# A change to a kernel

A Trainium2 kernel in raw Bass. Each change is traced through the code before it is run; then its result is given, and at the end why.

## The inputs

From the reference program:

~~~python
kernel_name = 'mk_decoder_postln_d1_seqx_r4_5c9d6a'
~~~

The reference program's inputs, by name, type and shape:

~~~text
x: float32 [16, 256, 256]
ctx_1024: float32 [16, 77, 256]
L0_attn_W_qkv: float32 [256, 768]
L0_attn_W_out: float32 [256, 256]
L0_xattn_Wq: float32 [256, 256]
L0_xattn_bq: float32 [256]
L0_xattn_Wk: float32 [256, 256]
L0_xattn_bk: float32 [256]
L0_xattn_Wv: float32 [256, 256]
L0_xattn_bv: float32 [256]
L0_xattn_Wo: float32 [256, 256]
L0_xattn_bo: float32 [256]
L0_ffn_router_w: float32 [256, 14]
L0_ffn_w1: float32 [14, 256, 512]
L0_ffn_b1: float32 [14, 512]
L0_ffn_w2: float32 [14, 512, 256]
L0_ffn_b2: float32 [14, 256]
~~~

## The kernel

This version passes the check below. Parts that the changes do not touch are left out, as marked.

~~~python
from contextlib import ExitStack
import concourse.bass as bass
import numpy as np
from concourse import mybir
P = 128
F32 = mybir.dt.float32
U32 = mybir.dt.uint32
I32 = mybir.dt.int32
ALU = mybir.AluOpType
ACT = mybir.ActivationFunctionType
AX = mybir.AxisListType.X
EPS = 1e-5
class Signal:
    def __init__(self, sem, per, unit=1):
        self.sem, self.per, self.unit = sem, per, unit
    def at(self, b, k=None):
        k = self.per - 1 if k is None else k
        return (b * self.per + (k + 1)) * self.unit
def wait(eng, sig, b, k=None):
    if isinstance(b, int) and b < 0:
        return
    eng.wait_ge(sig.sem, sig.at(b, k))
def decoder_layer(nc, x, ctx_in, w_qkv, w_out, wq, bq, wk, bk, wv, bv, wo, bo, router_w, w1, b1, w2, b2, out):
    B, S, D = x.shape
    K2 = ctx_in.shape[1]
    E, _, F = w1.shape
# ... lines 27 to 31 left out
    KC = D // P
# ... lines 33 to 36 left out
    NT = B * S // P
    TPB = S // P
    NTILE = NT + E - 1
# ... lines 40 to 46 left out
    assert (KC, NSEG, TPB, HH, DH, SEG // 2 * HH) == (2, 2, 2, 8, 16, 512) and 4 * K2 <= 512
# ... lines 48 to 50 left out
    with ExitStack() as top:
# ... lines 52 to 65 left out
        logits = alloc(top, "logits", [P, TPB, E])
        lmax = alloc(top, "lmax", [P, TPB])
        ldif = alloc(top, "ldif", [P, TPB, E])
        lexp = alloc(top, "lexp", [P, TPB, E])
        lsum = alloc(top, "lsum", [P, TPB])
        ismax = alloc(top, "ismax", [P, TPB, E])
        best = alloc(top, "best", [P, TPB])
        onehot = alloc(top, "onehot", [P, RW])
        before = alloc(top, "before", [P, RW])
        rank = alloc(top, "rank", [P, TPB, E])
        place_i = alloc(top, "place_i", [P, TPB], U32)
        member = alloc(top, "member", [P, TPB, 2])
        member_no = member[:].bitcast(U32)[:, :, 0]
        batch_step = alloc(top, "batch_step", [P, TPB], U32)
# ... lines 80 to 91 left out
        plan_i = alloc(top, "plan_i", [P, 2, NTILE], I32)
# ... lines 93 to 100 left out
        with ExitStack() as part1:
# ... lines 102 to 113 left out
            xs = sb1("xs", [P, TPB, D])
            xres = sb1("xres", [P, TPB, D])
# ... lines 116 to 136 left out
            x1 = sb1("x1", [P, TPB, D])
            x1r = sb1("x1r", [P, TPB, D])
            x1T = sb1("x1T", [P, KC, S])
# ... lines 140 to 146 left out
            x2s = sb1("x2s", [P, TPB, D])
            x2T = sb1("x2T", [P, KC, S])
        fill = x2T[:].rearrange("p c s -> p (c s)")
# ... lines 150 to 153 left out
        with ExitStack() as part2:
            def sb2(name, shape, dt=F32):
                return alloc(part2, name, shape, dt)
            slots = sb2("slots", [P, NTILE, 2])
# ... lines 158 to 184 left out
        xres_loaded = signal("xres_loaded", 1, 16)
        ctx_loaded = signal("ctx_loaded", 1, 16)
        experts_loaded = signal("experts_loaded", 2, 16)
        x2_stored = [signal(f"x2_stored{t}", 1, 16) for t in range(TPB)]
        UN = {"a": 2, "x": 4}
        sc_done = {u: signal(f"sc_done_{u}", n) for u, n in UN.items()}
        pT_done = {u: signal(f"pT_done_{u}", n) for u, n in UN.items()}
        pv_done = {u: signal(f"pv_done_{u}", n) for u, n in UN.items()}
# ... lines 193 to 197 left out
        pT_copied = {u: signal(f"pT_copied_{u}", n) for u, n in UN.items()}
        scaled = {u: signal(f"scaled_{u}", n) for u, n in UN.items()}
        o_taken = {u: signal(f"o_taken_{u}", n) for u, n in UN.items()}
        JN = {"xT": 2, "q": 2, "k": 1, "v": 2, "oa": 2, "x1T": 2, "ctxT": 1, "kx": 1, "qx": 2, "vT": 1, "vx": 2, "ox": 2,
              "x2T": 2, "rt": 1, "rk": 1}
        computed = {j: signal(f"computed_{j}", n) for j, n in JN.items()}
        taken = {j: signal(f"taken_{j}", n) for j, n in JN.items()}
        kblk_made = signal("kblk_made", 1)
        kxblk_made = signal("kxblk_made", 1)
        x1r_made = signal("x1r_made", 1)
        stats_done = {n: signal(f"stats_done{n}", 2) for n in (1, 2)}
        mean_done = {n: signal(f"mean_done{n}", 2) for n in (1, 2)}
        eps_added = {n: signal(f"eps_added{n}", 2) for n in (1, 2)}
        rstd_done = {n: signal(f"rstd_done{n}", 2) for n in (1, 2)}
        ln_done = {n: signal(f"ln_done{n}", 2) for n in (1, 2)}
        STAGES = ("max", "less_max", "is_max", "weigh", "first", "count", "onehot", "count_tile", "gate_sum", "gate",
                  "pick", "place")
        routed = signal("routed", len(STAGES))
        gate_exp_done = signal("gate_exp_done", 1)
        token_stepped = signal("token_stepped", 1)
        entered = [signal(f"entered{t}", 1, 16) for t in range(TPB)]
        part1_signals = [routed, gate_exp_done, token_stepped, x_loaded, xres_loaded,
                         ctx_loaded, *x2_stored, kblk_made, kxblk_made, x1r_made]
        for group in (sc_done, pT_done, pv_done, max_done, sub_done, exp_done, sum_done, rec_done, pT_copied,
                      scaled, o_taken, computed, taken, stats_done, mean_done, eps_added, rstd_done, ln_done):
# ... lines 223 to 231 left out
        f_names = ("xgT_done", "xgT_copied", "h_done", "w1_copied_act", "w1_copied_dve",
                   "gelu_done", "y_done",
                   "bias_added", "res_done", "st3_done", "mv3_done", "ve3_done", "rs3_done", "ln3_done")
# ... lines 235 to 244 left out
        JOBS = [
            [("ctxT", 0, 2), ("kx", 0, 2), ("ox", 0, 3), ("vT", 0, 2), ("x1T", 1, 2)],
            [("qx", 0, 2), ("qx", 1, 2), ("vx", 0, 2)],
            [("x2T", 0, 3), ("vx", 1, 2), ("ox", 1, 3)],
            [("oa", 0, 1), ("xT", 0, 0), ("xT", 1, 0)],
            [("k", 0, 0), ("rk", 0, 4), ("oa", 1, 1), ("v", 0, 0), ("q", 0, 0), ("q", 1, 0)],
            [("x2T", 1, 3), ("v", 1, 0), ("x1T", 0, 1), ("rt", 0, 3)],
# ... lines 252 to 299 left out
        def unit_before(n, i, by):
            for back in range(by, 24, by):
                u = unit_at(n - back, i)
                if exists(u[2]):
                    return u[:3]
            return None
        def wait_for(eng, signals, event):
            if event is not None:
                wait(eng, signals[event[0]], event[2], event[1])
# ... lines 309 to 320 left out
        def norm_batch(which, s, i):
            return i - (3 if which == 2 else 1 if s >= 3 else 2)
# ... lines 323 to 339 left out
        def for_tiles(eng, one, extra):
            for j in range(NTILE + extra):
                one(j, j // XR, j % XR)
        def w1_copy(eng, copy, c, name, j, m):
            e = eng.value_load(e_i[0:1, j:j + 1], min_val=0, max_val=E - 1)
            wait(eng, f["h_done"], j - 2)
# ... lines 346 to 350 left out
        def settled(eng):
            eng.sem_inc(carried.sem, 1)
        def sp_iteration(sp, i):
            p, a, c, z = i, i - 1, i - 2, i - 3
            if exists(a):
                wait(sp, taken["oa"], a - 1, 1)
                sp.dma_start(xres[:], x_tiles(a)).then_inc(xres_loaded.sem, 16)
                wait(sp, computed["ctxT"], a - 1)
                sp.dma_start(ctx_s[0:K2, :], row_of(ctx_in, a)).then_inc(ctx_loaded.sem, 16)
            if exists(z):
                sp.wait_ge(ln_done[2].sem, ln_done[2].at(z, 0))
                sp.dma_start(x2_tile(z, 0), x2s[:, 0, :]).then_inc(x2_stored[0].sem, 16)
                sp.wait_ge(ln_done[2].sem, ln_done[2].at(z, 1))
                sp.dma_start(x2_tile(z, 1), x2s[:, 1, :]).then_inc(x2_stored[1].sem, 16)
            if not isinstance(i, int) or i < B - 1:
                sp.wait_ge(computed["xT"].sem, computed["xT"].at(p))
# ... lines 367 to 373 left out
        def x2_tile(b, t):
            v = x2_dram.rearrange("(b t p) d -> b t p d", t=TPB, p=P)
# ... lines 376 to 389 left out
        def _(sp):
# ... lines 391 to 407 left out
            sp.dma_start(flat_lists[:, half:], fill[:, 0:2 * (LIST_ROWS // P) - half]).then_inc(lists_filled.sem, 16)
            for i in range(B + LAST_LAG):
                sp_iteration(sp, i)
                if i < E:
                    load_experts(sp, i)
            sp.wait_ge(plan_ready.sem, 1)
            tail_of_part1(sp)
            for sig in entered:
                sp.wait_ge(sig.sem, sig.at(B - 1))
            def slots_load(j, g, m):
                row = sp.value_load(row_i[0:1, j:j + 1], min_val=0, max_val=LIST_ROWS - P)
                wait_ring(sp, slots_loaded, g, m, XR)
                with nc.allow_non_contiguous_dma("a token's number and weight"):
                    sp.dma_start(slots[:, j], lists[bass.ds(row, P), :]).then_inc(slots_loaded[m].sem, 16)
            def one(j, g, m):
                if j + SLOTS_AHEAD < NTILE:
                    slots_load(j + SLOTS_AHEAD, g + (m + SLOTS_AHEAD) // XR, (m + SLOTS_AHEAD) % XR)
                e = sp.value_load(e_i[0:1, j:j + 1], min_val=0, max_val=E - 1)
                wait(sp, f["bias_added"], j - XR)
                wait_ring(sp, b2_loaded, g, m, XR)
                src = b2[bass.ds(e, 1), :].to_broadcast([P, D])
                sp.dma_start(b2r[:, m, :], src).then_inc(b2_loaded[m].sem, 16)
            for j in range(SLOTS_AHEAD):
                slots_load(j, 0, j)
            for_tiles(sp, one, 0)
        def transpose(dst, src):
            return nc.tensor.transpose(dst, src, ident[:])
        def pe_scores(pe, n, i):
            kind, k, b, par = unit_at(n, i)
            if not exists(b):
# ... lines 438 to 445 stand in the diff
                        last = nc.tensor.matmul(ps_s[:, r, h * RH * KEYS:(h + 1) * RH * KEYS],
# ... lines 447 to 454 stand in the diff
                    last = nc.tensor.matmul(ps_s[:, r, 0:RH * K2], qxT[rows, h, t * P:(t + 1) * P],
                                            kxblk[rows, h].rearrange("p h k -> p (h k)"),
                                            start=True, stop=True)
            last.then_inc(sc_done[kind].sem, 1)
        def pe_probT(pe, n, i):
            kind, k, b, par = unit_at(n, i)
# ... lines 461 to 467 stand in the diff
                last = transpose(ps_t[0:cols, c // 4, (c % 4) * P:(c % 4) * P + P],
                                 prob[:, n % 3, c * P:c * P + cols])
            last.then_inc(pT_done[kind].sem, 1)
        def pe_attend(pe, n, i):
# ... lines 472 to 481 stand in the diff
                        chunk = (r * KC + h) * (RH // 2) + of_row
                        pair = h * (HH // 2) + g
                        last = nc.tensor.matmul(ps_o[32 * g:32 * g + 32, h * P:(h + 1) * P],
# ... lines 485 to 491 stand in the diff
                        c = 2 * g * K2 // P + part
                        rows = LASTROWS if c == CH - 1 else P
                        off = 32 * (g - G0[c])
                        last = nc.tensor.matmul(ps_o[32 * g:32 * g + 32, 0:P], vX[0:rows, c, h, off:off + 32],
                                                probT[0:rows, par, c * P:(c + 1) * P],
                                                start=(part == 0), stop=(part == 1))
            last.then_inc(pv_done[kind].sem, 1)
        def pe_job(pe, n, job, k, b, i):
            dst = bank_of(n)
            wait_for(pe, taken, job_before(n, i))
            def project(lhs, rhs, dst=dst, width=D):
                for c in range(KC):
                    last = nc.tensor.matmul(dst[:, 0:width], lhs(c), rhs(c), start=(c == 0), stop=(c == KC - 1))
                return last
            cols = slice(k * P, (k + 1) * P)
            if job == "xT":
                pe.wait_ge(x_loaded.sem, x_loaded.at(b))
                for c in range(KC):
                    last = transpose(dst[:, c * P:(c + 1) * P], xs[:, k, c * P:(c + 1) * P])
            elif job == "x1T":
                pe.wait_ge(ln_done[1].sem, ln_done[1].at(b, k))
                for c in range(KC):
                    last = transpose(dst[:, c * P:(c + 1) * P], x1[:, k, c * P:(c + 1) * P])
            elif job == "x2T":
                pe.wait_ge(ln_done[2].sem, ln_done[2].at(b, k))
                for c in range(KC):
                    last = transpose(dst[:, c * P:(c + 1) * P], x2s[:, k, c * P:(c + 1) * P])
            elif job == "ctxT":
                pe.wait_ge(ctx_loaded.sem, ctx_loaded.at(b))
# ... lines 521 to 523 left out
            elif job == "q":
                pe.wait_ge(taken["xT"].sem, taken["xT"].at(b))
                last = project(lambda c: wqkv_s[:, c, cols], lambda c: xT[:, c, :])
            elif job == "k":
                pe.wait_ge(taken["xT"].sem, taken["xT"].at(b))
# ... lines 529 to 531 left out
            elif job == "v":
                pe.wait_ge(taken["xT"].sem, taken["xT"].at(b))
# ... lines 534 to 538 left out
            elif job == "oa":
                pe.wait_ge(o_taken["a"].sem, o_taken["a"].at(b, k))
                last = project(lambda c: oTa[:, c, cols], lambda c: wout_s[:, c, :])
            elif job == "qx":
                pe.wait_ge(taken["x1T"].sem, taken["x1T"].at(b))
                last = project(lambda c: wT[:, 0, c, cols], lambda c: x1T[:, c, :])
            elif job == "kx":
                pe.wait_ge(taken["ctxT"].sem, taken["ctxT"].at(b))
# ... lines 547 to 549 left out
            elif job == "vT":
                pe.wait_ge(taken["ctxT"].sem, taken["ctxT"].at(b))
                for h in range(KC):
                    last = project(lambda c: wT[:, 2, c, h * P:(h + 1) * P], lambda c: ctxT[:, c, :], dst[:, h * P:], K2)
            elif job == "vx":
                pe.wait_ge(taken["vT"].sem, taken["vT"].at(b))
                settled(pe)
# ... lines 557 to 564 left out
            elif job == "ox":
                pe.wait_ge(o_taken["x"].sem, o_taken["x"].at(b, 2 * k + 1))
                last = project(lambda c: oTx[:, c, cols], lambda c: wT[:, 3, c, :])
            elif job == "rt":
                pe.wait_ge(taken["x2T"].sem, taken["x2T"].at(b))
                for t in range(TPB):
                    last = project(lambda c: x2T[:, c, t * P:(t + 1) * P], lambda c: router_s[:, c, :],
                                   dst[:, t * RW:], RW)
            elif job == "rk":
                pe.wait_ge(routed.sem, routed.at(b, STAGES.index("count_tile")))
                nc.tensor.matmul(dst[:, 0:RW], tri[:], onehot[:], start=True, stop=False)
                last = nc.tensor.matmul(dst[:, 0:RW], ones[:], before[:], start=False, stop=True)
            last.then_inc(computed[job].sem, 1)
        def pe_weights(pe, s):
            if s == 0:
                pe.wait_ge(square_loaded.sem, square_loaded.at(0))
                pe.wait_ge(w_loaded.sem, 16 * N_LOADS)
                for job in ("xT", "q", "k", "v"):
                    pe.wait_ge(taken[job].sem, taken[job].at(0))
# ... lines 584 to 596 left out
            elif s == 2:
                pe.wait_ge(consts_ready.sem, 1)
                pe.wait_ge(bo_ready.sem, 1)
        def pe_iteration(pe, i):
            for s in range(6):
                for what, job in step_of(PE_ORDER[s], s, i):
                    if what == "scores":
                        pe_scores(pe, s, i)
                    elif what == "probT":
                        pe_probT(pe, s - 2, i)
                    elif what == "attend":
                        pe_attend(pe, s - 3, i)
                    else:
                        pe_job(pe, *job, i)
                if isinstance(i, int) and i == 1:
                    pe_weights(pe, s)
        @block.tensor
        def _(pe):
            pe.wait_ge(ident_made.sem, 1)
            pe.wait_ge(qkv_loaded.sem, qkv_loaded.at(0))
            every_batch(pe, pe_iteration)
            pe.wait_ge(sub_done["x"].sem, sub_done["x"].at(B - 1))
            nc.tensor.matmul(ps_s[:, 0, 0:RW], ones[:], before[:], start=True, stop=False)
            nc.tensor.matmul(ps_s[:, 0, 0:RW], ones[:], onehot[:], start=False, stop=True).then_inc(total_done.sem, 1)
            pe.wait_ge(plan_made.sem, 2)
            for c in range(2):
                last = nc.tensor.matmul(ps_s[:, 1, c * RW:(c + 1) * RW], plan_f[:, c:c + 1].to_broadcast([P, P]),
                                        ident[:, 0:RW], start=True, stop=True)
            last.then_inc(plan_spread.sem, 1)
            pe.wait_ge(plan_ready.sem, 1)
# ... lines 627 to 633 stand in the diff
            def expert_of(j):
                return pe.value_load(e_i[0:1, j:j + 1], min_val=0, max_val=E - 1)
            def one(j, g, m):
                if 1 <= j <= NTILE:
# ... lines 638 to 646 stand in the diff
                                                    w1b[:, m % 2, c, u * P:(u + 1) * P],
                                                    xgT[:, m % 2, c * P:(c + 1) * P],
                                                    start=(c == 0), stop=(c == KC - 1))
                    last.then_inc(f["h_done"].sem, 1)
# ... lines 651 to 658 stand in the diff
                                                start=(c == 0), stop=(c == FC - 1))
                    last.then_inc(f["y_done"].sem, 1)
            for _ in range(5):
                nc.tensor.matmul(ps_t[:, 0, :], ident[:], w1s[:, 0, 0, :], start=True, stop=True)
            gathered_rows(0, 0, 0)
            for_tiles(pe, one, 1)
        def act_probT(act, n, i):
            kind, k, b, par = unit_at(n, i)
# ... lines 667 to 673 stand in the diff
                nc.scalar.copy(probT[:, par, 0:512], ps_t[:, 0, :])
                last = nc.scalar.copy(probT[0:LASTROWS, par, 512:640], ps_t[0:LASTROWS, 1, 0:P])
            last.then_inc(pT_copied[kind].sem, 1)
        def act_take_o(act, n, i):
            kind, k, b, par = unit_at(n, i)
            if not exists(b):
# ... lines 680 to 691 stand in the diff
            kind, k, b, par = unit_at(n, i)
            if not exists(b):
                return
            width = H * KEYS if kind == "a" else HH * K2
            act.wait_ge(sub_done[kind].sem, sub_done[kind].at(b, k))
            nc.scalar.activation(prob[:, n % 3, 0:width], prob[:, n % 3, 0:width], ACT.Exp,
                                 scale=SCALE).then_inc(exp_done[kind].sem, 1)
        def act_take(act, n, job, k, b):
            src = bank_of(n)
            act.wait_ge(computed[job].sem, computed[job].at(b, k))
# ... lines 702 to 722 stand in the diff
                for o in range(2):
# ... lines 724 to 751 stand in the diff
        def act_gate_exp(act, b):
# ... lines 753 to 759 stand in the diff
            if s == 0:
                act.wait_ge(squares_done.sem, 1)
                for n in range(4):
                    nc.scalar.copy(wT[:, n].rearrange("p c d -> p (c d)"), w_banks[n])
                nc.scalar.copy(b1t[:], ps_m[:, 1, 0:E * FC]).then_inc(wT_drained.sem, 1)
                act.wait_ge(consts_ready.sem, 1)
                act.wait_ge(lists_filled.sem, lists_filled.at(0))
        def act_iteration(act, i):
            for s in range(6):
                for what, job in step_of(ACT_ORDER[s], s, i, lambda j: j not in BY_DVE):
                    if what == "probT":
                        act_probT(act, s - 2, i)
                    elif what == "take_o":
                        act_take_o(act, s - 3, i)
                    elif what == "exp":
                        act_exp(act, s, i)
                    elif what == "gate_exp":
                        act_gate_exp(act, i - 4)
                    else:
                        act_take(act, *job)
                if isinstance(i, int) and i == 1:
                    act_weights(act, s)
        @block.scalar
        def _(act):
            every_batch(act, act_iteration)
            act.wait_ge(plan_ready.sem, 1)
# ... lines 786 to 792 stand in the diff
                    w1_copy(act, nc.scalar.copy, 0, "w1_copied_act", j + 1, m + 1)
# ... lines 794 to 800 stand in the diff
                    last.then_inc(f["gelu_done"].sem, 1)
                if j + 1 < NTILE:
                    rows_copy(j + 1, m + 1)
            act.wait_ge(experts_loaded.sem, 32 * E)
            w1_copy(act, nc.scalar.copy, 0, "w1_copied_act", 0, 0)
            rows_copy(0, 0)
            for_tiles(act, one, 0)
        def unit_views(kind, par, third):
            if kind == "a":
                return (ps_s[:].rearrange("p b (h k) -> p (b h) k", k=KEYS),
                        prob[:, third, :].rearrange("p (h k) -> p h k", k=KEYS), H, mx[:, par, :],
                        mx[:, par, :, None].to_broadcast([P, H, KEYS]))
            return (ps_s[:, :, 0:4 * K2].rearrange("p b (h k) -> p b h k", k=K2),
                    prob[:, third, 0:HH * K2].rearrange("p (b h k) -> p b h k", b=2, k=K2), HH,
                    mx[:, par, 0:HH].rearrange("p (b h) -> p b h", b=2),
                    mx[:, par, 0:HH].rearrange("p (b h) -> p b h", b=2)[:, :, :, None].to_broadcast([P, 2, 4, K2]))
        def dve_max(dve, n, i):
            kind, k, b, par = unit_at(n, i)
            if not exists(b):
                return
            s, p, _, m, mb = unit_views(kind, par, n % 3)
            dve.wait_ge(sc_done[kind].sem, sc_done[kind].at(b, k))
            nc.vector.tensor_reduce(m, s, axis=AX, op=ALU.max).then_inc(max_done[kind].sem, 1)
        def dve_less_max(dve, n, i):
            kind, k, b, par = unit_at(n, i)
            if not exists(b):
# ... lines 827 to 833 stand in the diff
            if not exists(b):
                return
            heads, width = (H, KEYS) if kind == "a" else (HH, K2)
            dve.wait_ge(exp_done[kind].sem, exp_done[kind].at(b, k))
            nc.vector.tensor_reduce(den[:, par, 0:heads],
                                    prob[:, n % 3, 0:heads * width].rearrange("p (h k) -> p h k", k=width),
                                    axis=AX, op=ALU.add).then_inc(sum_done[kind].sem, 1)
        def dve_reciprocal(dve, n, i):
            kind, k, b, par = unit_at(n, i)
            if not exists(b):
# ... lines 844 to 850 stand in the diff
            dve.wait_ge(computed[job].sem, computed[job].at(b, k))
            if job == "vx":
                wait(dve, pv_done["x"], b - 1)
                runs = [[0, 1], [2]] if k == 0 else [[3, 4]]
                for run in runs:
                    lo, hi = v_dims(run[0])
                    m, at, skip = len(run), v_column(n, run[0], 0), 32 * G0[run[0]] - lo
                    values = ps_m[:, n % MB, at:at + m * KC * (hi - lo)].rearrange("p (c h j) -> p c h j", c=m, h=KC)
                    last = nc.vector.tensor_tensor(vX[:, run[0]:run[0] + m], values[:, :, :, skip:skip + 64],
                                                   vmask[:, run[0]:run[0] + m, None, :].to_broadcast([P, m, KC, 64]),
                                                   ALU.mult)
                last.then_inc(taken[job].sem, 1)
                return
            if job == "rk":
                nc.vector.tensor_copy(rank[:], src[:, 0:TPB * E].rearrange("p (t e) -> p t e", t=TPB)).then_inc(
                    taken[job].sem, 1)
                return
# ... lines 868 to 877 stand in the diff
            if not exists(b):
                return
            wait(dve, taken["oa" if which == 1 else "ox"], b, k)
            nc.vector.bn_stats(st[:, 2 * (which - 1) + k, :], sums(which, k)[:]).then_inc(stats_done[which].sem, 1)
        def dve_mean(dve, which, k, b):
            if not exists(b):
# ... lines 884 to 891 stand in the diff
        def dve_layernorm(dve, which, k, b):
            if not exists(b):
                return
# ... lines 895 to 905 stand in the diff
                                    ALU.subtract, ALU.mult).then_inc(ln_done[which].sem, 1)
        def dve_route(dve, stage, b):
            if not exists(b):
                return
            n = STAGES.index(stage)
            if n == 0:
                dve.wait_ge(taken["rt"].sem, taken["rt"].at(b))
                wait(dve, routed, b - 1)
            else:
                dve.wait_ge(routed.sem, routed.at(b, n - 1))
            rows = rev[:, None, :].to_broadcast([P, TPB, E])
            hot = onehot[:, 0:TPB * E].rearrange("p (t e) -> p t e", t=TPB)
# ... lines 918 to 924 stand in the diff
                last = nc.vector.tensor_tensor(ismax[:], logits[:], lmax[:, :, None].to_broadcast([P, TPB, E]),
                                               ALU.is_equal)
            elif stage == "weigh":
                last = nc.vector.tensor_tensor(ismax[:], ismax[:], rows, ALU.mult)
            elif stage == "first":
                last = nc.vector.tensor_reduce(best[:], ismax[:], axis=AX, op=ALU.max)
            elif stage == "count":
                last = nc.vector.tensor_tensor(before[:, 0:E], before[:, E:2 * E], onehot[:, E:2 * E], ALU.add)
            elif stage == "onehot":
                last = nc.vector.tensor_tensor(hot, rows, best[:, :, None].to_broadcast([P, TPB, E]), ALU.is_equal)
            elif stage == "count_tile":
                last = nc.vector.tensor_tensor(before[:, E:2 * E], before[:, 0:E], onehot[:, 0:E], ALU.add)
            elif stage == "gate_sum":
                dve.wait_ge(gate_exp_done.sem, gate_exp_done.at(b))
                last = nc.vector.tensor_reduce(lsum[:], lexp[:], axis=AX, op=ALU.add)
            elif stage == "gate":
                for t in range(TPB):
                    wait(dve, entered[t], b - 1)
                last = nc.vector.reciprocal(member[:, :, 1], lsum[:])
            elif stage == "pick":
# ... lines 945 to 952 stand in the diff
        def dve_weights(dve, s):
            if s == 1:
                dve.wait_ge(wT_ready.sem, 1)
                dve.wait_ge(w_loaded.sem, 16 * N_LOADS)
                nc.vector.tensor_tensor(bo_s[:], ps_m[:, 2, 0:D], bo_s[:], ALU.add).then_inc(bo_ready.sem, 1)
                dve.wait_ge(consts_ready.sem, 1)
        def dve_iteration(dve, i):
            stages = iter(STAGES)
            for s in range(6):
                for what, job in step_of(DVE_ORDER[s], s, i, lambda j: j in BY_DVE):
                    if what == "route":
                        dve_route(dve, next(stages), i - 4)
                    elif what == "sum":
                        dve_sum(dve, s - 1, i)
                    elif what == "reciprocal":
                        dve_reciprocal(dve, s - 1, i)
                    elif what == "max":
                        dve_max(dve, s, i)
                    elif what == "less_max":
                        dve_less_max(dve, s, i)
                    elif what[:-2] in ("stats", "mean", "layernorm"):
                        which, k = norm_of(what)
                        do = {"stats": dve_stats, "mean": dve_mean, "layernorm": dve_layernorm}[what[:-2]]
                        do(dve, which, k, norm_batch(which, s, i))
                    else:
                        dve_take(dve, *job)
                if isinstance(i, int) and i == 1:
                    dve_weights(dve, s)
        @block.vector
        def _(dve):
# ... lines 983 to 995 left out
            dve.wait_ge(routed.sem, routed.at(B - 1))
# ... lines 997 to 1009 left out
            nc.vector.tensor_scalar(plan_f[:, 0:1], start_f[:], float(P), None, ALU.mult).then_inc(plan_made.sem, 1)
            dve.wait_ge(plan_spread.sem, 1)
            plan = ps_s[:, 1, 0:2 * RW].rearrange("p (c j) -> p c j", c=2)
            nc.vector.tensor_copy(plan_i[:], plan[:, :, 0:NTILE]).then_inc(plan_ready.sem, 1)
            dve.wait_ge(plan_ready.sem, 1)
            tail_of_part1(dve)
            def one(j, g, m):
                two_back, three_back = 2 <= j <= NTILE + 1, 3 <= j <= NTILE + 2
                q, r = (m - 2) % 2, (m - 2) % XR
                if two_back:
                    wait(dve, f["y_done"], j - 2)
                    wait_ring(dve, b2_loaded, g, m, 2)
                    nc.vector.tensor_tensor(yb[:, q, :], ps_m[:, q, 0:D], b2r[:, r, :], ALU.add).then_inc(
                        f["bias_added"].sem, 1)
                if three_back:
                    q3, r3 = (m - 3) % 2, (m - 3) % XR
                    wait(dve, f["rs3_done"], j - 3)
                    wait_ring(dve, stored, g, m, 3 + XR)
                    nc.vector.tensor_scalar(yo[:, r3, :], ys[:, q3, :], mv3[:, q3, 0:1], rs3[:, q3:q3 + 1],
                                            ALU.subtract, ALU.mult).then_inc(f["ln3_done"].sem, 1)
                if two_back:
                    wait(dve, f["bias_added"], j - 2)
                    nc.vector.scalar_tensor_tensor(ys[:, q, :], yb[:, q, :], slots[:, j - 2, 1:2], xg[:, r, :],
                                                   ALU.mult, ALU.add).then_inc(f["res_done"].sem, 1)
                if j + 1 < NTILE:
                    w1_copy(dve, nc.vector.tensor_copy, 1, "w1_copied_dve", j + 1, m + 1)
                if two_back:
                    wait(dve, f["res_done"], j - 2)
                    nc.vector.bn_stats(st3[:, q, :], ys[:, q, :]).then_inc(f["st3_done"].sem, 1)
                    wait(dve, f["st3_done"], j - 2)
# ... lines 1040 to 1047 stand in the diff
            w1_copy(dve, nc.vector.tensor_copy, 1, "w1_copied_dve", 0, 0)
            for_tiles(dve, one, 3)
        def pool_rstd(pool, which, k, b):
            if not exists(b):
# ... lines 1052 to 1058 stand in the diff
                rstd_done[which].sem, 1)
        def pool_scale(pool, n, i):
            kind, k, b, par = unit_at(n, i)
            if not exists(b):
                return
            heads, width = (H, KEYS) if kind == "a" else (HH, K2)
            pool.wait_ge(rec_done[kind].sem, rec_done[kind].at(b, k))
            p = prob[:, n % 3, 0:heads * width].rearrange("p (h k) -> p h k", k=width)
            nc.gpsimd.tensor_tensor(p, p, rden[:, par, 0:heads, None].to_broadcast([P, heads, width]),
                                    ALU.mult).then_inc(scaled[kind].sem, 1)
        def pool_kxblk(pool, b):
# ... lines 1070 to 1076 stand in the diff
            last.then_inc(kxblk_made.sem, 1)
        def pool_x1r(pool, b):
# ... lines 1079 to 1092 stand in the diff
                    kmask[:, None, :, None].to_broadcast([P, NSEG, RH, KEYS]), ALU.mult)
            last.then_inc(kblk_made.sem, 1)
        def pool_weights(pool, s):
            if s == 5:
                pool.wait_ge(bo_ready.sem, 1)
                pool.wait_ge(lists_filled.sem, lists_filled.at(0))
        def pool_iteration(pool, i):
            for s in range(6):
                for what in POOL_ORDER[s]:
                    if what == "scale":
                        pool_scale(pool, s - 1, i)
                    elif what == "kxblk":
                        pool_kxblk(pool, i - 2)
                    elif what == "x1r":
                        pool_x1r(pool, i - 2)
                    elif what == "kblk":
                        pool_kblk(pool, i)
                    elif what == "enter":
                        pool_enter(pool, i - 4)
                    else:
                        which, k = norm_of(what)
                        pool_rstd(pool, which, k, norm_batch(which, s, i))
                if isinstance(i, int) and i == 1:
                    pool_weights(pool, s)
        def pool_enter(pool, b):
            if not exists(b):
                return
            if isinstance(b, int) and b == 0:
                pool.sem_inc(token_stepped.sem, 1)
            else:
                for t in range(TPB):
                    wait(pool, entered[t], b - 1)
                settled(pool)
                nc.gpsimd.tensor_tensor(member_no, member_no, batch_step[:], ALU.add).then_inc(
                    token_stepped.sem, 1)
            for t in range(TPB):
                pool.wait_ge(routed.sem, routed.at(b))
                pool.wait_ge(token_stepped.sem, token_stepped.at(b))
                settled(pool)
                nc.gpsimd.indirect_dma_start(lists, bass.IndirectOffsetOnAxis(ap=place_i[:, t:t + 1], axis=0),
                                             member[:, t, :], None, bounds_check=LIST_ROWS - 1,
                                             oob_is_err=False).then_inc(entered[t].sem, 16)
        @block.gpsimd
        def _(pool):
# ... lines 1137 to 1169 left out
            link(g.iota(member_no, pattern=[[P, TPB]], base=0, channel_multiplier=1))
# ... lines 1171 to 1184 left out
            for t in range(TPB):
                pool.wait_ge(x2_stored[t].sem, 16 * B)
            def gather(j, g, m):
# ... lines 1188 to 1191 left out
                settled(pool)
# ... lines 1193 to 1195 left out
            def one(j, g, m):
                if j + ROWS_AHEAD < NTILE:
                    gather(j + ROWS_AHEAD, g + (m + ROWS_AHEAD) // XR, (m + ROWS_AHEAD) % XR)
                if j >= 4:
# ... lines 1200 to 1202 left out
                    settled(pool)
# ... lines 1204 to 1207 left out
                if 2 <= j <= NTILE + 1:
# ... lines 1209 to 1211 left out
                    settled(pool)
                    nc.gpsimd.tensor_tensor(rs3[:, q:q + 1], ve3[:, q:q + 1], neg_half[:], ALU.pow).then_inc(
                        f["rs3_done"].sem, 1)
# ... lines 1215 to 1217 left out
            for j in range(NTILE - XR, NTILE):
# ... lines 1219 to 1236 left out
~~~

## The check

Each version is built for the chip and then run in the instruction-level simulator with its race detector on. The run must end, and the outputs must be finite and agree with the reference within bounds. A version can fail by a data race, a semaphore race, a deadlock, NaN or inf, wrong values, a read of memory that it has not written, or a refusal by the build. The simulator fills memory that was never written with NaN and refuses most reads of bytes that still belong to an earlier tile. The race detector takes semaphore waits and drains, with what follows from them, as order. Queue order serves between TensorE's matmuls and transposes, except in the row-tile case below; on another engine it does not order a compute instruction's write after an earlier compute instruction's read, whatever the distance. It also counts as data races, when nothing orders them, two engines on one PSUM bank and 32-partition quadrant, reads included; two matmuls from different row tiles of one tiling mode into one bank and quadrant; and two Pool instructions in which different Q7 cores both read or both write the same 16 partitions, the cores being counted from each operand's start partition. A wait on an engine's compute instruction covers its earlier compute instructions. Most reads of SBUF or PSUM bytes last written under another tensor's name are refused, padding included.

## Change 1, to the kernel above

~~~diff
--- before.py
+++ after.py
@@ -438,8 +438,8 @@
                 return
             wait_for(pe, sub_done, unit_before(n, i, 1))
             if kind == "a":
-                pe.wait_ge(taken["q"].sem, taken["q"].at(b))
-                pe.wait_ge(kblk_made.sem, kblk_made.at(b))
+                if k == 0:
+                    pe.wait_ge(kblk_made.sem, kblk_made.at(b))
                 for h in range(KC):
                     for r in range(RT):
                         rows = slice(r * RROWS, (r + 1) * RROWS)
@@ -447,8 +447,9 @@
                                                 qT[rows, h, k * SEG:(k + 1) * SEG],
                                                 kblk[rows, h, k].rearrange("p h k -> p (h k)"), start=True, stop=True)
             else:
-                pe.wait_ge(taken["qx"].sem, taken["qx"].at(b))
-                pe.wait_ge(kxblk_made.sem, kxblk_made.at(b))
+                if k == 0:
+                    pe.wait_ge(taken["qx"].sem, taken["qx"].at(b))
+                    pe.wait_ge(kxblk_made.sem, kxblk_made.at(b))
                 t, h = k // 2, k % 2
                 for r in range(RT):
                     rows = slice(r * RROWS, (r + 1) * RROWS)
@@ -461,7 +462,6 @@
             if not exists(b):
                 return
             pe.wait_ge(scaled[kind].sem, scaled[kind].at(b, k))
-            wait_for(pe, pT_copied, unit_before(n, i, 1))
             width = H * KEYS if kind == "a" else HH * K2
             for c in range(-(-width // P)):
                 cols = min(P, width - c * P)
@@ -472,10 +472,8 @@
             kind, k, b, par = unit_at(n, i)
             if not exists(b):
                 return
-            wait_for(pe, o_taken, unit_before(n, i, 1))
             pe.wait_ge(pT_copied[kind].sem, pT_copied[kind].at(b, k))
             if kind == "a":
-                pe.wait_ge(taken["v"].sem, taken["v"].at(b))
                 for h in range(KC):
                     for g in range(HH // 2):
                         r, of_row = divmod(g, RH // 2)
@@ -485,7 +483,6 @@
                                                 vA[:, k, 32 * pair:32 * pair + 32],
                                                 probT[:, par, chunk * P:(chunk + 1) * P], start=True, stop=True)
             else:
-                pe.wait_ge(taken["vx"].sem, taken["vx"].at(b))
                 h = k % 2
                 for part in range(2):
                     for g in range(HH // 2):
@@ -627,7 +624,6 @@
             pe.wait_ge(experts_loaded.sem, 32 * E)
             def gathered_rows(j, g, m):
                 wait_ring(pe, gathered, g, m)
-                wait(pe, f["xgT_copied"], j - 2)
                 for c in range(KC):
                     last = transpose(ps_x[m % 2][:, c * P:(c + 1) * P], xg[:, m, c * P:(c + 1) * P])
                 last.then_inc(f["xgT_done"].sem, 1)
@@ -638,9 +634,7 @@
                     e_before = expert_of(j - 1)
                 if j < NTILE:
                     pe.wait_ge(f["xgT_copied"].sem, f["xgT_copied"].at(j))
-                    pe.wait_ge(f["w1_copied_act"].sem, f["w1_copied_act"].at(j))
                     pe.wait_ge(f["w1_copied_dve"].sem, f["w1_copied_dve"].at(j))
-                    wait(pe, f["gelu_done"], j - 2)
                     for u in range(FC):
                         for c in range(KC):
                             last = nc.tensor.matmul(ps_s[:, m % 2, u * P:(u + 1) * P],
@@ -651,8 +645,9 @@
                 if j + 1 < NTILE:
                     gathered_rows(j + 1, g + (m + 1) // XR, (m + 1) % XR)
                 if 1 <= j <= NTILE:
-                    wait(pe, f["gelu_done"], j - 1)
-                    wait(pe, f["bias_added"], j - 3)
+                    if j == NTILE:
+                        wait(pe, f["gelu_done"], j - 1)
+                        wait(pe, f["bias_added"], j - 3)
                     for c in range(FC):
                         last = nc.tensor.matmul(ps_m[:, (m - 1) % 2, 0:D], hT[:, (m - 1) % 2, c, :],
                                                 w2s[:, bass.ds(e_before, 1), c, :].rearrange("p a f -> p (a f)"),
@@ -667,7 +662,6 @@
             if not exists(b):
                 return
             act.wait_ge(pT_done[kind].sem, pT_done[kind].at(b, k))
-            wait_for(act, pv_done, unit_before(n, i, 2))
             if kind == "a":
                 last = nc.scalar.copy(probT[:, par, :], ps_t[:].rearrange("p b n -> p (b n)"))
             else:
@@ -680,12 +674,10 @@
                 return
             act.wait_ge(pv_done[kind].sem, pv_done[kind].at(b, k))
             if kind == "a":
-                wait(act, computed["oa"], b - 1, k)
                 last = nc.scalar.copy(oTa[:, :, k * SEG:(k + 1) * SEG],
                                       ps_o[:, 0:256].rearrange("p (c n) -> p c n", c=KC))
             else:
                 t, h = k // 2, k % 2
-                wait(act, computed["ox"], b - 1, t)
                 last = nc.scalar.copy(oTx[:, h, t * P:(t + 1) * P], ps_o[:, 0:P])
             last.then_inc(o_taken[kind].sem, 1)
         def act_exp(act, n, i):
@@ -702,21 +694,16 @@
             pair = src.rearrange("p (c n) -> p c n", c=KC)
             cols = slice(k * P, (k + 1) * P)
             if job == "xT":
-                wait(act, computed["q"], b - 1)
-                wait(act, computed["v"], b - 1)
                 nc.scalar.copy(xT[:, :, cols], pair)
                 grid = pair.rearrange("p c (r o k e) -> p c r o k e", o=2, k=8, e=2)
                 dst = xkT[:, :, k].rearrange("p c (r o k) -> p c r o k", o=2, k=8)
                 for o in range(2):
                     last = nc.scalar.copy(dst[:, :, :, o, :], grid[:, :, :, o, :, o])
             elif job == "q":
-                wait(act, sc_done["a"], b - 1)
                 last = nc.scalar.copy(qT[:, k, :], src)
             elif job == "k":
-                wait(act, kblk_made, b - 1)
                 last = nc.scalar.copy(kT[:].rearrange("p c s k -> p (c s k)"), src)
             elif job == "v":
-                wait(act, pv_done["a"], b - 1)
                 if isinstance(b, int) and b == 0:
                     act.wait_ge(dve2.sem, 1)
                 dst = vA[:, k, :].rearrange("p (g o d) -> p g o d", o=2, d=DH)
@@ -724,28 +711,20 @@
                     rows = slice(o * KEYS, (o + 1) * KEYS)
                     last = nc.scalar.copy(dst[rows, :, o, :], src[rows, 0:P].rearrange("p (g d) -> p g d", d=DH))
             elif job == "x1T":
-                wait(act, computed["qx"], b - 1)
                 last = nc.scalar.copy(x1T[:, :, cols], pair)
             elif job == "ctxT":
-                wait(act, computed["kx"], b - 1)
-                wait(act, computed["vT"], b - 1)
                 last = nc.scalar.copy(ctxT[:], pair[:, :, 0:K2])
             elif job == "vT":
-                wait(act, computed["vx"], b - 1)
                 for h in range(KC):
                     last = nc.scalar.copy(vT3[:, h], pair[:, h, None, 0:K2].to_broadcast([P, 3, K2]))
             elif job == "kx":
-                wait(act, kxblk_made, b - 1)
                 for c in range(KC):
                     last = nc.scalar.activation(kxT[:, c, :], pair[:, c, 0:K2], ACT.Identity, bias=bk_s[:, c:c + 1])
             elif job == "qx":
-                wait(act, sc_done["x"], b - 1)
                 last = nc.scalar.activation(qxT[:, k, :], src, ACT.Identity, bias=bq_s[:, k:k + 1])
             elif job == "x2T":
-                wait(act, computed["rt"], b - 1)
                 last = nc.scalar.copy(x2T[:, :, cols], pair)
             elif job == "rt":
-                wait(act, routed, b - 1, STAGES.index("is_max"))
                 last = nc.scalar.copy(logits[:], src[:, 0:TPB * RW].rearrange("p (t e) -> p t e", t=TPB)[:, :, 0:E])
             last.then_inc(taken[job].sem, 1)
         BY_DVE = ("oa", "ox", "vx", "rk")
@@ -753,7 +732,6 @@
             if not exists(b):
                 return
             act.wait_ge(routed.sem, routed.at(b, STAGES.index("less_max")))
-            wait(act, routed, b - 1, STAGES.index("gate_sum"))
             nc.scalar.activation(lexp[:].rearrange("p t e -> p (t e)"), ldif[:].rearrange("p t e -> p (t e)"),
                                  ACT.Exp).then_inc(gate_exp_done.sem, 1)
         def act_weights(act, s):
@@ -786,7 +764,6 @@
             tail_of_part1(act)
             def rows_copy(j, m):
                 act.wait_ge(f["xgT_done"].sem, f["xgT_done"].at(j))
-                wait(act, f["h_done"], j - 2)
                 nc.scalar.copy(xgT[:, m % 2, :], ps_x[m % 2][:, 0:D]).then_inc(f["xgT_copied"].sem, 1)
             def one(j, g, m):
                 if j + 1 < NTILE:
@@ -794,7 +771,6 @@
                 if j < NTILE:
                     e = act.value_load(e_i[0:1, j:j + 1], min_val=0, max_val=E - 1)
                     act.wait_ge(f["h_done"].sem, f["h_done"].at(j))
-                    wait(act, f["y_done"], j - 2)
                     for c in range(FC):
                         last = nc.scalar.activation(hT[:, m % 2, c, :], ps_s[:, m % 2, c * P:(c + 1) * P], ACT.Gelu,
                                                     bias=b1t[:, bass.ds(e * FC + c, 1)])
@@ -827,7 +803,6 @@
                 return
             s, p, _, m, mb = unit_views(kind, par, n % 3)
             dve.wait_ge(max_done[kind].sem, max_done[kind].at(b, k))
-            wait_for(dve, pT_done, unit_before(n, i, 3))
             nc.vector.tensor_tensor(p, s, mb, ALU.subtract).then_inc(sub_done[kind].sem, 1)
         def dve_sum(dve, n, i):
             kind, k, b, par = unit_at(n, i)
@@ -844,7 +819,6 @@
                 return
             heads = H if kind == "a" else HH
             dve.wait_ge(sum_done[kind].sem, sum_done[kind].at(b, k))
-            wait_for(dve, scaled, unit_before(n, i, 2))
             nc.vector.reciprocal(rden[:, par, 0:heads], den[:, par, 0:heads]).then_inc(rec_done[kind].sem, 1)
         def dve_take(dve, n, job, k, b):
             src = bank_of(n)
@@ -868,10 +842,10 @@
             which = 1 if job == "oa" else 2
             s = sums(which, k)
             if job == "oa":
-                dve.wait_ge(xres_loaded.sem, xres_loaded.at(b))
+                if k == 0:
+                    dve.wait_ge(xres_loaded.sem, xres_loaded.at(b))
                 add = xres[:, k, :]
             else:
-                dve.wait_ge(x1r_made.sem, x1r_made.at(b))
                 add = x1r[:, k, :]
             nc.vector.tensor_tensor(s[:], src, add, ALU.add).then_inc(taken[job].sem, 1)
         def dve_stats(dve, which, k, b):
@@ -884,8 +858,6 @@
                 return
             q = 2 * (which - 1) + k
             dve.wait_ge(stats_done[which].sem, stats_done[which].at(b, k))
-            wait(dve, eps_added[which], b - 1, k)
-            settled(dve)
             nc.vector.bn_aggr(mv[:, q, :], st[:, q, :]).then_inc(mean_done[which].sem, 1)
         def sums(which, k):
             return ((sum1, sum1b), (sum2, sum2b))[which - 1][k]
@@ -895,11 +867,8 @@
             q = 2 * (which - 1) + k
             dve.wait_ge(rstd_done[which].sem, rstd_done[which].at(b, k))
             if which == 1:
-                wait(dve, computed["x1T"], b - 1, 1)
-                wait(dve, x1r_made, b - 1)
                 dst = x1
             else:
-                wait(dve, computed["x2T"], b - 1, k)
                 wait(dve, x2_stored[k], b - 1)
                 dst = x2s
             nc.vector.tensor_scalar(dst[:, k, :], sums(which, k)[:], mv[:, q, 0:1], rstd[:, q:q + 1],
@@ -918,7 +887,6 @@
             if stage == "max":
                 last = nc.vector.tensor_reduce(lmax[:], logits[:], axis=AX, op=ALU.max)
             elif stage == "less_max":
-                wait(dve, gate_exp_done, b - 1)
                 last = nc.vector.tensor_tensor(ldif[:], logits[:], lmax[:, :, None].to_broadcast([P, TPB, E]),
                                                ALU.subtract)
             elif stage == "is_max":
@@ -945,8 +913,6 @@
                 dve.wait_ge(taken["rk"].sem, taken["rk"].at(b))
                 last = nc.vector.tensor_tensor(rank[:], rank[:], hot, ALU.mult)
             elif stage == "place":
-                for t in range(TPB):
-                    wait(dve, entered[t], b - 1)
                 with nc.allow_low_precision("a row's number, whole and below 2**24"):
                     last = nc.vector.tensor_reduce(place_i[:], rank[:], axis=AX, op=ALU.add)
             last.then_inc(routed.sem, 1)
@@ -1040,8 +1006,6 @@
                     settled(dve)
                     nc.vector.bn_aggr(mv3[:, q, :], st3[:, q, :]).then_inc(f["mv3_done"].sem, 1)
                     wait(dve, f["mv3_done"], j - 2)
-                    wait(dve, f["rs3_done"], j - 4)
-                    settled(dve)
                     nc.vector.tensor_scalar(ve3[:, q:q + 1], mv3[:, q, 1:2], EPS, None, ALU.add).then_inc(
                         f["ve3_done"].sem, 1)
             dve.wait_ge(experts_loaded.sem, 32 * E)
@@ -1052,7 +1016,6 @@
                 return
             q = 2 * (which - 1) + k
             pool.wait_ge(mean_done[which].sem, mean_done[which].at(b, k))
-            wait(pool, ln_done[which], b - 1, k)
             nc.gpsimd.tensor_tensor(ve[:, q:q + 1], mv[:, q, 1:2], eps[:], ALU.add).then_inc(eps_added[which].sem, 1)
             pool.wait_ge(eps_added[which].sem, eps_added[which].at(b, k))
             nc.gpsimd.tensor_tensor(rstd[:, q:q + 1], ve[:, q:q + 1], neg_half[:], ALU.pow).then_inc(
@@ -1070,7 +1033,6 @@
             if not exists(b):
                 return
             pool.wait_ge(taken["kx"].sem, taken["kx"].at(b))
-            wait(pool, sc_done["x"], b - 1)
             for h in range(KC):
                 last = nc.gpsimd.tensor_tensor(kxblk[:, h], kxT[:, h, None, :].to_broadcast([P, RH, K2]),
                                                kmask[:, :, None].to_broadcast([P, RH, K2]), ALU.mult)
@@ -1079,14 +1041,12 @@
             if not exists(b):
                 return
             pool.wait_ge(ln_done[1].sem, ln_done[1].at(b))
-            wait(pool, taken["ox"], b - 1)
             nc.gpsimd.tensor_tensor(x1r[:], x1[:], bo_s[:, None, :].to_broadcast([P, TPB, D]),
                                     ALU.add).then_inc(x1r_made.sem, 1)
         def pool_kblk(pool, b):
             if not exists(b):
                 return
             pool.wait_ge(taken["k"].sem, taken["k"].at(b))
-            wait(pool, sc_done["a"], b - 1)
             for h in range(KC):
                 last = nc.gpsimd.tensor_tensor(
                     kblk[:, h], kT[:, h, :, None, :].to_broadcast([P, NSEG, RH, KEYS]),
~~~

### Trace

1. Hunks in order.
 - pe_scores: `taken["q"]` goes; `kblk_made`, `taken["qx"]` and `kxblk_made` are kept at k == 0 only (qT, kblk, qxT, kxblk).
 - pe_probT and pe_attend lose `pT_copied`, `o_taken`, `taken["v"]`, `taken["vx"]` (ps_t, ps_o, vA, vX).
 - PE part 2 loses the `xgT_copied` j-2, `w1_copied_act` and `gelu_done` j-2 waits; `gelu_done` j-1 and `bias_added` j-3 stay only at j == NTILE (ps_x, ps_s, ps_m, hT).
 - ACT loses write-after-read waits (probT, oTa, oTx, xT, xkT, qT, kT, vA, x1T, ctxT, vT3, kxT, qxT, x2T, logits, lexp, xgT, hT).
 - DVE loses waits for prob, rden, x1r, mv, x1, x2s, ldif, place_i and ve3; `xres_loaded` stays at k == 0.
 - Pool loses `ln_done`, `sc_done` and `taken["ox"]` (ve, rstd, kxblk, x1r, kblk).
 No shape, address or operand changes.

2. PE in part 2. ACT's `one(j-1)` issues w1_copy(j), gelu(j-1), then `rows_copy(j)`. PE's h(j) waits `xgT_copied.at(j)`, whose later place on ACT covers w1_copied_act(j), gelu(j-1) and gelu(j-2). For j = 1, y(0) needs gelu(0), and that is covered. At j = NTILE there is no h, and `if j == NTILE` supplies the wait. For `bias_added` j-3: DVE `one(j-1)` issues bias_added(j-3) before w1_copy(j), so `w1_copied_dve.at(j)` covers it. For ps_x, gathered_rows(j+1) comes after the wait for xgT_copied(j), which covers j-1. Closed.

3. ACT and DVE in part 2. Does gelu(j) overwrite hT while y(j-2) reads it? PE issues h(j-1), rows(j), y(j-2), then h(j). ACT waits `h_done.at(j)`, and matmuls complete in program order. rows_copy(j) follows w1_copy(j), which has `wait(eng, f["h_done"], j - 2)`. For ve3 at j = 4, the three_back block has already waited rs3_done(1), which covers rs3_done(0). Nothing is lost here.

4. Where do the attention units sit? "oa" 0 is at step 3 with lag 1 and attend runs unit s-3, so unit 0 is a/k=0 of batch i-1 and unit 1 is a/k=1. The x units are 2 to 5 with lag 2, which agrees with ox 0 at step 0 with lag 3. The body of unit_at is left out; this layout is inferred from the printed lags.

5. The `taken["q"]` hunk. For b = 0 the scores run at i = 1, step 0, and read `qT[rows, h, k * SEG:(k + 1) * SEG]` for h = 0 and 1. ACT writes `qT[:, k, :]` in takes q0 and q1 at i = 0, step 4. What orders q1's write before this read?
 - `kblk_made.at(0)`: pool_kblk waits only `taken["k"].at(b)`. JOBS[4] reads k, rk, oa 1, v 0, q 0, q 1, so k's take precedes both q takes if ACT follows that list. A wait on k covers earlier ACT work, not later work.
 - `wait_for(pe, sub_done, unit_before(...))`: no earlier unit exists, so it does nothing.

6. Could a bank wait on PE supply the order? `ps_m[:, 2, 0:D]` shows at least three banks. ps_s and ps_t are indexed over two banks each and ps_o is another, so 2 + 2 + 1 + 3 fills the eight banks and MB would be 3. Numbering the jobs through JOBS gives xT 12 and 13, k 14, v0 17, q0 18, q1 19, v1 21, x1T0 22. Modulo 3, q0 is in bank 0, q1 in bank 1, v1 in bank 0, x1T0 in bank 1.
 At i = 0 only lag 0 jobs exist. v1 waits q0's take. The next user of bank 1, x1T0 with lag 1, does not exist. Nothing waits for q1's take.

7. A middle trip, b = 1: x1T0 of batch 0 exists at i = 1, step 5, and its bank wait is q1 of batch 1, so scores at i = 2 are covered. The last batch is covered likewise. Only b = 0 is open. `pe_weights` does wait `taken["q"].at(0)`, but it is called after the step's loop, so after step 0's scores at i = 1. The second unit (n = 1) is covered by it; the first is not.

8. The x branch keeps `taken["qx"]` at k == 0, and later units follow in PE order, so qxT and kxblk stay covered.

9. ps_t and ps_o. probT(n) overwrites ps_t after pT_copied(n-1) if PE issues attend(n-1) before probT(n) within a step. ps_o is likewise covered if take_o comes before probT on ACT. PE_ORDER and ACT_ORDER are left out, so neither is judged. `taken["v"]` closes, because pT_copied comes from ACT at step 2, after v's takes.

10. ACT's removed waits. Take q(b) follows exp a(b-1), which waited sub_done and through it sc_done. Take k(b) follows the same exp, hence kblk_made(b-1). v0 at step 4 follows take_o of unit 0 at step 3; v1 at step 5 follows take_o of unit 1. xT(b) follows the takes of q(b-1) and v(b-1). All these close.

11. DVE and Pool. bn_aggr(b) follows layernorm(b-1), which waited rstd_done(b-1), so eps_added is covered; stats_done(b) covers DVE's own earlier read. rstd(b) on Pool waits mean_done(b), later on DVE than layernorm(b-1). place follows gate's `entered` waits, and less_max follows gate_sum(b-1). For x1r into ox, computed ox leads back through pT and scaled to Pool; it is covered if Pool's x1r precedes scale of unit 3, whose order is left out.

12. Weighing. The first batch's read of qT[:, 1] by TensorE against ScalarE's q1 take has no printed wait between them. It rests on ACT following JOBS order and on MB = 3, both supported but not printed. It would be met before any other place and reported as an unordered write and read of SBUF, even if the timing happens to deliver right values. The hidden-order items in step 9 would be the same kind of fault. The forecast is a data race, with some room for an unseen order that takes k after q.

Verdict before the run: it fails with a data race (chance of passing: 36 in 100).

### Result

The version failed with a data race.

~~~text
RaceCondition: Single-core race (core 0)
WRITE(qT) without proper synchronization with prior op READ(qT) which is PE instruction #23, but this WRITE is only synchronized with PE instructions through #16.
Prior Instruction I-1743 :  PE Matmult out=[dt.float32@ps_s_set+256:[[1024, 128], [1, 256]]] in=[dt.float32@kblk_set+512:[[1024, 64], [1, 256]], dt.float32@qT_set+256:[[512, 64], [1, 128]]] start_tensor_calc=True stop_tensor_calc=True tile_size=(64, 128) tile_position=(0, 0) 
Current Instruction I-7809 : ACT TensorCopy wait:S[computed_q]>=2 out=[dt.float32@qT_set+256:[[512, 128], [1, 256]]] in=[dt.float32@ps_m_set+512:[[1536, 128], [1, 256]]]  update:S[taken_q]++1
~~~

## Trying a fix

Steps 5 to 7 found this. `S[computed_q]>=2` is q1's take for b = 0, writing `qT_set+256` from bank 1; PE #23 is unit 0's h = 1 read there. PE needs `taken["q"]` before k == 0; `kblk_made` cannot cover this later take.

~~~diff
--- before.py
+++ after.py
@@ -440,4 +440,5 @@
             if kind == "a":
                 if k == 0:
+                    pe.wait_ge(taken["q"].sem, taken["q"].at(b))
                     pe.wait_ge(kblk_made.sem, kblk_made.at(b))
                 for h in range(KC):
~~~

`taken["q"].at(b)` counts both q takes, so qT is whole before unit 0, and unit 1 follows in PE order. The takes precede these scores without needing them, so no deadlock is expected. The left-out orders could still hide a race on ps_t, ps_o, rden or x1r behind the first report. The remaining printed chains close, so a pass is likely. Chance of passing: 86 in 100.

The patched version passed the check.

The pass confirms that waiting for both q takes before unit 0 cures the fault. The patched version was not run on a chip. The patch takes back one removed wait, at k == 0 only; unit 1 still goes without its own. From batch 1 on it is likely redundant, since step 7 finds only batch 0 open. The other hunks passed together; no run tested one alone. The printed code shows no other place to mend.

## Why change 1 failed

The rule comes from the check: a read and a write of the same bytes on two engines need an order that semaphore waits or drains give, directly or through other engines. Before the change, `pe.wait_ge(taken["q"].sem, taken["q"].at(b))` gave it directly to each "a" unit.

A chip could give wrong values too. The Trainium skill's architecture page says engines synchronise only through semaphores, and unsynced access to the same memory is a real hazard; the matmul could read qT before it is filled.

The trace in hindsight. The forecast was right, and by the real cause. Step 5 decided it, with steps 6 and 7 ruling out other orders and confining the fault to batch 0's first unit.

Steps 4 and 6 rested partly on inference from left-out lines: the unit layout, MB and the job order. The message settles MB and fits the job numbering: ps_m has a row of 1536 elements, three banks of 512, and q1's source is at +512, bank 1. Recounting JOBS gives q0 18, q1 19, v1 21 and x1T0 22, as step 6 says.

Step 9's doubt over ps_t and ps_o depended on hidden orders. The patched version leaves those waits out and passed, so no such race was found there; the same holds for x1r in step 11.

To carry over. When a wait on one producer is dropped because another signal seems to imply it, check on every batch, the first included, that some remaining wait before the read is met only after that producer's last write: here `kblk_made` followed the k take, not the q takes, and for batch 0 the job whose bank wait orders the later batches does not exist.
